# A change to a kernel

A Trainium2 kernel in Tile for eight cores. Each change is traced through the code before it is run; then its result is given, and at the end why.

## The inputs

From the reference program:

~~~python
kernel_name = 'mk_seq_preln_d1_jaxref_r8_eff347'
~~~

The reference program's inputs, by name, type and shape, before any split over the cores:

~~~text
L0_attn_x: bfloat16 [2, 1024, 128]
L0_attn_Wq: bfloat16 [128, 128]
L0_attn_bq: bfloat16 [128]
L0_attn_Wk: bfloat16 [128, 128]
L0_attn_bk: bfloat16 [128]
L0_attn_Wv: bfloat16 [128, 128]
L0_attn_bv: bfloat16 [128]
L0_attn_Wo: bfloat16 [128, 128]
L0_attn_bo: bfloat16 [128]
L0_ffn_ln1_w: bfloat16 [128]
L0_ffn_ln1_b: bfloat16 [128]
L0_ffn_ln2_w: bfloat16 [128]
L0_ffn_ln2_b: bfloat16 [128]
L0_ffn_smha_sim: bfloat16 [128, 8]
L0_ffn_smha_gates: bfloat16 [8]
L0_ffn_q_proj: bfloat16 [8, 128, 128]
L0_ffn_k_proj: bfloat16 [8, 128, 128]
L0_ffn_v_proj: bfloat16 [8, 128, 128]
L0_ffn_o_proj: bfloat16 [8, 128, 128]
L0_ffn_moe_sim: bfloat16 [128, 8]
L0_ffn_moe_gates: bfloat16 [8]
L0_ffn_w1: bfloat16 [8, 128, 128]
L0_ffn_w2: bfloat16 [8, 128, 128]
~~~

## The kernel

This version passes the check below.

~~~python
import concourse.bass as bass
from concourse import mybir
from concourse.libnrt import ArmIdentity, PhysicalAddress, get_dma_mask_from_physical
F32 = mybir.dt.float32
F16 = mybir.dt.float16
BF16 = mybir.dt.bfloat16
AF = mybir.ActivationFunctionType
ALU = mybir.AluOpType
AX = mybir.AxisListType
NEG = -1.0e30
NF0, NF1, NFA, NFB, NF2 = 7, 1, 1, 2, 1
NU = ((2, 384), (1, 512), (1, 128), (1, 512), (0, 0), (0, 0), (0, 0), (0, 0))
NG0, NG1, NG2, NG3 = 0, ((0, 0, 0), (0, 2, 4)), 6, 0
def input_shard_spec():
    return {"L0_attn_x": (None, ("core_a", "core_b", "hbm"), None)}
def bc(ap, axis, n):
    shape = list(ap.shape)
    shape.insert(axis, n)
    return ap.unsqueeze(axis).broadcast_to(shape)
def kernel(tc, ins, outs):
    nc = tc.nc
    V, S, P, T, SY = nc.vector, nc.scalar, nc.gpsimd, nc.tensor, nc.sync
    ET = mybir.EngineType
    out = outs[0]
    I = {k.replace("L0_", ""): v for k, v in ins.items()}
    x = I["attn_x"]
    with (
        tc.sbuf_pool(name="sb", bufs=1) as sb,
        tc.sbuf_pool(name="sg", bufs=5) as sgp,
        tc.psum_pool(name="ps", bufs=2) as psp,
        tc.psum_pool(name="pq", bufs=1) as pqp,
        tc.psum_pool(name="pa", bufs=1) as pap,
        tc.manual_schedule(engines={ET.PE, ET.DVE, ET.Activation, ET.Pool, ET.SP}),
    ):
        def mm():
            return psp.tile([128, 1024], F32, tag="mm", name="mm")
        turn = [0]
        def ms(dt=F32, w=None):
            w = turn[0] if w is None else w
            turn[0] = 1 - w
            return pqp.tile([128, 512 if dt == F32 else 1024], dt, tag="ms%d" % w, name="ms%d" % w)
        def tile(shape, dt, name):
            return sb.tile(shape, dt, name=name)
        acc0 = pap.tile([128, 512], F32, tag="acc0", name="acc0")
        acc1 = pap.tile([128, 512], F32, tag="acc1", name="acc1")
        acc = [acc0, acc1]
        xb = tile([128, 2, 128], BF16, "xb")
        SY.dma_start(out=xb[:], in_=x.rearrange("b p c -> p b c"))
        wraw = tile([128, 4, 128], BF16, "wraw")
        brow = tile([1, 4, 128], BF16, "brow")
        S.dma_start(out=wraw[:, 0, :], in_=I["attn_Wk"][:, :])
        SY.dma_start(out=wraw[:, 1, :], in_=I["attn_Wq"][:, :])
        S.dma_start(out=wraw[:, 2, :], in_=I["attn_Wv"][:, :])
        for i, n in enumerate(["attn_bk", "attn_bv", "attn_bq"]):
            SY.dma_start(out=brow[:, [0, 2, 1][i], :], in_=I[n][:].unsqueeze(0))
        SY.dma_start(out=wraw[:, 3, :], in_=I["attn_Wo"][:, :])
        gb = tile([128, 2, 8], BF16, "gb")
        SY.dma_start(out=gb[:, 0, :], in_=I["ffn_smha_gates"][:].partition_broadcast(128))
        SY.dma_start(out=gb[:, 1, :], in_=I["ffn_moe_gates"][:].partition_broadcast(128))
        simb = tile([128, 2, 8], BF16, "simb")
        SY.dma_start(out=simb[:, 0, :], in_=I["ffn_smha_sim"][:, :])
        SY.dma_start(out=simb[:, 1, :], in_=I["ffn_moe_sim"][:, :])
        SY.dma_start(out=brow[:, 3, :], in_=I["attn_bo"][:].unsqueeze(0))
        bocol = tile([128, 1], BF16, "bocol")
        SY.dma_start(out=bocol[:], in_=I["attn_bo"][:].unsqueeze(1))
        lnb = tile([128, 4], BF16, "lnb")
        lnB = tile([128, 4, 128], BF16, "lnB")
        LN = ["ffn_ln1_w", "ffn_ln1_b", "ffn_ln2_w", "ffn_ln2_b"]
        for i, n in enumerate(LN):
            SY.dma_start(out=lnb[:, i : i + 1], in_=I[n][:].unsqueeze(1))
        zb = tile([128, 512], BF16, "zb")
        V.memset(zb[:], 0.0)
        ones16 = tile([128, 128], F16, "ones16")
        P.memset(ones16[:], 1.0)
        onesb = tile([128, 128], BF16, "onesb")
        V.memset(onesb[:], 1.0)
        idf = tile([128, 128], F32, "idf")
        P.memset(idf[:], 0.0)
        P.affine_select(out=idf[:], in_=idf[:], compare_op=ALU.not_equal, fill=1.0, base=0,
                        pattern=[[-1, 128]], channel_multiplier=1)
        mh = tile([128, 16], F32, "mh")
        P.memset(mh[:], -0.5)
        phalf = tile([128, 2], F32, "phalf")
        P.memset(phalf[:], 0.5)
        vall = tile([128, 8 * 256 + 16], F16, "vall")
        P.memset(vall[:, 2048:2064], 0.0)
        wkq = tile([128, 2, 2, 256], BF16, "wkq")
        V.memset(wkq[:], 0.0)
        idb = tile([128, 128], BF16, "idb")
        V.tensor_copy(idb[:], idf[:])
        pm = tile([128, 2], F32, "pm")
        for par in range(2):
            V.tensor_reduce(out=pm[:, par : par + 1],
                            in_=idf[:].rearrange("p (a two s) -> p a two s", two=2, s=16)[:, :, par, :],
                            axis=AX.XY, op=ALU.add)
        wosel = tile([128, 2, 4, 128], BF16, "wosel")
        V.memset(wosel[:], 0.0)
        wosel2 = tile([128, 2, 128], BF16, "wosel2")
        V.memset(wosel2[:], 0.0)
        eps = tile([128, 2], F32, "eps")
        V.memset(eps[:, 0:1], 1e-5)
        V.memset(eps[:, 1:2], 1e-10)
        S.preload_act_table_set("natural_log_exp_and_others")
        def fill(n, w=512, dst=None):
            for _ in range(n):
                T.matmul((acc1 if dst is None else dst)[:, 0:w], lhsT=zb[:, 0:128], rhs=zb[:, 0:w], start=True, stop=True)
        fill(NF0)
        kall = [tile([128, 8, 128 + 4 * g], F16, "kall%d" % g) for g in range(2)]
        k2all = [tile([128, 8, 128], F16, "k2all%d" % b) for b in range(2)]
        v2all = [tile([128, 8, 128], F16, "v2all%d" % b) for b in range(2)]
        yall = [tile([64, 8, 256], BF16, "yall%d" % b) for b in range(2)]
        vall3 = vall[:, 0:2048].rearrange("p (r f) -> p r f", r=8)
        with tc.collective(replica_groups=[list(range(8))],
                           shared_outs=[vall3] + [t[:] for t in kall + k2all + v2all + yall], sems=9) as cc:
            s_v, *sx = cc.sems
            s_k2, s_v2, s_y, s_k = sx[0:2], sx[2:4], sx[4:6], sx[6:8]
            def bcast(dst, src, sem):
                cc.remote_dma_broadcast_einops(dst, src, remote_sem=sem, repeat="R p f -> S p R f")
                cc.wait_inc(sem, 16, acquire=[dst])
            def stats(src, mv, b, name):
                st = tile([128, 6], F32, name + "st%d" % b)
                V.bn_stats(st[:], src)
                return lambda: V.bn_aggr(mv[:, b, :], st[:])
            mv0 = tile([128, 2, 2], F32, "mv0")
            for ag in [stats(xb[:, b, :], mv0, b, "l0") for b in range(2)]:
                ag()
            r0l = tile([128, 2], F32, "r0l")
            S.activation(r0l[:], mv0[:, :, 1], AF.Ln, bias=eps[:, 0:1])
            r0 = tile([128, 2], F32, "r0")
            S.activation(r0[:], r0l[:], AF.Exp, scale=-0.5)
            rows = tile([128, 7, 128], BF16, "rows")
            V.memset(rows[:], 0.0)
            xn = tile([128, 2, 128], F32, "xn")
            for b in range(2):
                V.tensor_scalar(xn[:, b, :], xb[:, b, :], mv0[:, b, 0:1], r0[:, b : b + 1], ALU.subtract, ALU.mult)
            pwt = ms()
            for i in range(3):
                T.matmul(pwt[:, i * 128 : i * 128 + 128], lhsT=wraw[:, i, :], rhs=idb[:], start=True, stop=True)
            wv = tile([128, 2, 128], BF16, "wv")
            def padw(kq, b, sgn):
                S.mul(wkq[:, kq, b, :].rearrange("p (h bb d) -> p h bb d", h=16, bb=2)[:, :, b, :],
                      pwt[:, kq * 128 : kq * 128 + 128].rearrange("p (h d) -> p h d", h=16), sgn)
            padw(0, 0, 1.0)
            padw(0, 1, -1.0)
            S.copy(wv[:, 0, :], pwt[:, 256:384])
            S.mul(wv[:, 1, :], pwt[:, 256:384], -1.0)
            padw(1, 0, 1.0)
            padw(1, 1, 1.0)
            pts = [ms(), acc0]
            for b in range(2):
                T.transpose(pts[b][:, 0:128], xn[:, b, :], idf[:])
            fill(1, 256)
            prow = rows[:, 0:4, :].rearrange("p (kq a) c -> p kq (a c)", kq=2)
            def bias_row(kq):
                for b in range(2):
                    dst = prow[0:1, kq, :].rearrange("p (h bb d) -> p h bb d", h=16, bb=2)[:, :, b, :]
                    V.tensor_scalar(dst, brow[:, kq, :].rearrange("p (h d) -> p h d", h=16),
                                    -1.0 if (kq == 0 and b == 1) else 1.0, None, ALU.mult)
            bias_row(0)
            xh = tile([128, 2, 256], F16, "xh")
            hx = [xh[:, hl, :].rearrange("p (b q) -> p b q", b=2) for hl in range(2)]
            for b in range(2):
                V.tensor_copy(hx[0][:, b, :], pts[b][:, 0:128])
            for b in range(2):
                V.tensor_tensor(hx[1][:, b, :], pts[b][:, 0:128], hx[0][:, b, :], ALU.subtract)
            bias_row(1)
            vrow = rows[:, 4:6, :]
            V.tensor_copy(vrow[0:1, 0, :], brow[:, 2, :])
            V.tensor_scalar(vrow[0:1, 1, :], brow[:, 2, :], -1.0, None, ALU.mult)
            pf = mm()
            def proj(kq, g, o, f=0):
                T.matmul(o, lhsT=prow[:, kq, g * 128 : g * 128 + 128], rhs=onesb[:], start=True, stop=False)
                for hl in range(2):
                    for b in range(2):
                        T.matmul(o, lhsT=wkq[:, kq, b, g * 128 : g * 128 + 128], rhs=xh[:, hl, b * 128 : b * 128 + 128],
                                 start=False, stop=(b == 1 and hl == 1))
                        if f and hl == 0 and b == 0:
                            fill(1, f, pf)
            kmine = tile([128, 260], F16, "kmine")
            qm = tile([128, 2, 2, 128], F16, "qm")
            def queries(g):
                pq = ms(w=1)
                proj(1, g, pq[:, 0:128])
                for par in range(2):
                    V.tensor_scalar(qm[:, g, par, :], pq[:, 0:128], pm[:, par : par + 1], None, ALU.mult)
            wo16 = wraw[:, 3, :].rearrange("p (h d) -> p h d", d=8)
            for b in range(2):
                V.tensor_scalar(wosel[:, b].rearrange("p i (j s) -> p (i j) s", j=4)[:, :, b * 8 : b * 8 + 8],
                                wo16, 64.0, None, ALU.mult)
            wop = tile([128, 4, 2, 128], BF16, "wop")
            def wo_t(b, pwo):
                for i in range(4):
                    T.matmul(pwo[:, i * 128 : i * 128 + 128], lhsT=wosel[:, b, i, :], rhs=idb[:], start=True, stop=True)
                V.tensor_copy(wop[:, :, b, :], pwo[:].rearrange("p (i c) -> p i c", i=4))
            proj(0, 0, acc1[:, 0:128], 384)
            S.copy(kmine[:, 0:128], acc1[:, 0:128])
            bcast(kall[0][:], kmine[:, 0:128], s_k[0])
            S.preload_act_table(AF.Sigmoid)
            fill(1, 256, pf)
            queries(0)
            pv = ms(w=0)
            for b in range(2):
                o = pv[:, b * 128 : b * 128 + 128]
                T.matmul(o, lhsT=onesb[:], rhs=vrow[:, b, :], start=True, stop=False)
                for hl in range(2):
                    T.matmul(o, lhsT=xh[:, hl, b * 128 : b * 128 + 128], rhs=wv[:, b, :], start=False, stop=(hl == 1))
            vmine = tile([128, 256], F16, "vmine")
            V.tensor_copy(vmine[:].rearrange("p (h bb d) -> p bb h d", h=16, bb=2), pv[:, 0:256].rearrange("p (bb h d) -> p bb h d", bb=2, h=16))
            bcast(vall3, vmine[:], s_v)
            proj(0, 1, acc0[:, 0:128])
            for g in range(2):
                T.matmul(pv[:, 256 + g : 257 + g], lhsT=vmine[:, g * 128 : g * 128 + 128], rhs=ones16[:, 0:1], start=True, stop=True)
            V.tensor_copy(kmine[:, 128:256], acc0[:, 0:128])
            V.tensor_copy(kmine[:, 256:258], pv[:, 256:258])
            V.tensor_tensor(kmine[:, 258:260], pv[:, 256:258], kmine[:, 256:258], ALU.subtract)
            bcast(kall[1][:], kmine[:, 128:260], s_k[1])
            P.tensor_copy(lnB[0:1, 0, 0:1], kmine[0:1, 128:129])
            for i, n in enumerate(LN):
                SY.dma_start(out=lnB[:, i, :], in_=I[n][:].partition_broadcast(128))
            big = {}
            for n in ["ffn_k_proj", "ffn_q_proj", "ffn_v_proj", "ffn_o_proj", "ffn_w1", "ffn_w2"]:
                t = tile([128, 8, 128], BF16, n)
                SY.dma_start(out=t[:], in_=I[n].rearrange("e c h -> c e h"))
                big[n] = t
            kp, vp, qp, op, w1, w2 = (big[n] for n in ["ffn_k_proj", "ffn_v_proj", "ffn_q_proj", "ffn_o_proj", "ffn_w1", "ffn_w2"])
            sg = tile([128, 2, 8], F32, "sgt")
            S.activation(sg[:], gb[:], AF.Sigmoid)
            woc = tile([128, 2, 128], BF16, "woc")
            svh = tile([128, 2, 2, 128], F16, "svh")
            sigs = {}
            def score(u):
                i, rp = divmod(u, 4)
                g, hf = divmod(i, 2)
                pS = mm()
                pS4 = pS[:].rearrange("p (a k f) -> p a k f", a=2, k=2)
                for k in range(2):
                    for a in range(2):
                        rt = 2 * hf + a
                        T.matmul(pS4[:, a, k, :],
                                 lhsT=kall[g][32 * rt : 32 * rt + 32, 2 * rp + k, 0:128],
                                 rhs=qm[32 * rt : 32 * rt + 32, g, :, :].rearrange("p a q -> p (a q)"),
                                 start=True, stop=True)
                sig = sgp.tile([128, 2, 2, 2, 128], F16, tag="sig", name="sig")
                S.activation(sig[:].rearrange("p a k r q -> p (a k r q)"), pS[:], AF.Sigmoid)
                sigs[u] = sig
            def av(u):
                i, rp = divmod(u, 4)
                sig = sigs[u]
                for k in range(2):
                    for a in range(2):
                        for par in range(2):
                            j = a * 2 + par
                            h = 4 * i + j
                            r = 2 * rp + k
                            T.matmul(acc[i % 2][32 * j : 32 * j + 32, i // 2 * 128 : i // 2 * 128 + 128],
                                     lhsT=vall[:, r * 256 + h * 16 : r * 256 + h * 16 + 32],
                                     rhs=sig[:, a, k, par, :], start=False, stop=False,
                                     skip_group_check=True, tile_position=(0, 32 * j))
            oh = tile([128, 4, 2, 128], F16, "oh")
            def o_evac(i):
                src = acc[i % 2][:, i // 2 * 128 : i // 2 * 128 + 128]
                V.tensor_scalar(oh[:, i, 0, :], src, 1.0 / 64.0, None, ALU.mult)
                V.scalar_tensor_tensor(oh[:, i, 1, :], src, 1.0 / 64.0, oh[:, i, 0, :], ALU.mult, ALU.subtract)
            def o_proj(i):
                for hl in range(2):
                    for b in range(2):
                        T.matmul(px[b], lhsT=oh[:, i, hl, :], rhs=wop[:, i, b, :],
                                 start=False, stop=(i == 3 and hl == 1), skip_group_check=True)
            px = [a[:, 256:384] for a in acc]
            score(0)
            queries(1)
            score(1)
            for i in range(2):
                T.matmul(acc[i][:, 0:384], lhsT=zb[:, 0:128], rhs=zb[:, 0:384], start=True, stop=False, skip_group_check=True)
            V.tensor_copy(rows[0:1, 6, :], brow[:, 3, :])
            V.tensor_scalar(wosel2[:].rearrange("p g (h bb d) -> p (g h) bb d", bb=2, d=8)[:, :, 1, :],
                            wo16, 64.0, None, ALU.mult)
            xbT = tile([128, 256], BF16, "xbT")
            g3 = tile([128, 3, 9], BF16, "g3")
            gr = tile([128, 9], F32, "gr")
            wg = tile([128, 2, 90], F16, "wg")
            def gate1(o, n, l_, r_, start=False):
                T.matmul(pl1[:, o : o + n], lhsT=l_, rhs=r_, start=start, stop=False, skip_group_check=True)
            def gate_o(i):
                for hl in range(2):
                    for t in range(2 - hl):
                        gate1(0, 18, oh[:, i, hl, :], wg[:, t, i * 18 : i * 18 + 18])
            simf = tile([128, 16], F32, "simf")
            lnw = tile([128, 4], F32, "lnw")
            gc = tile([128, 2, 9], F32, "gc")
            FC = tile([128, 2, 8], F32, "FC")
            Csq = tile([128, 4], F32, "Csq")
            id16 = tile([128, 128], F16, "id16")
            negones = tile([128, 128], BF16, "negones")
            ones32 = tile([128, 128], F32, "ones32")
            sq32 = tile([128, 20], F32, "sq32")
            sim32 = tile([128, 16], F32, "sim32")
            V.memset(ones32[:], 1.0)
            V.tensor_copy(sim32[:], simb[:].rearrange("p a e -> p (a e)"))
            V.tensor_copy(lnw[:], lnb[:])
            V.tensor_tensor(sq32[:, 0:16], sim32[:], sim32[:], ALU.mult)
            V.tensor_tensor(sq32[:, 16:20], lnw[:], lnw[:], ALU.mult)
            pid = nc.partition_id()
            ctab = tile([128, 8], F32, "ctab")
            P.iota(ctab[:], pattern=[[128, 8]], base=0, channel_multiplier=0, allow_small_or_imprecise_dtypes=True)
            it1 = tile([128, 1024], F32, "it1")
            P.iota(it1[:], pattern=[[1, 1024]], base=0, channel_multiplier=-1, allow_small_or_imprecise_dtypes=True)
            it2 = tile([128, 1024], F32, "it2")
            P.iota(it2[:], pattern=[[128, 8], [-1, 128]], base=0, channel_multiplier=1, allow_small_or_imprecise_dtypes=True)
            for u in range(16):
                if u + 2 < 16:
                    score(u + 2)
                if u % 2 or u == 14:
                    for w in [u - 1, u] if 0 < u < 14 else [u]:
                        av(w)
                if u == 0:
                    ft = ms(w=0)
                    pxt = ms(w=1)
                    for b in range(2):
                        T.matmul(pxt[:, b * 128 : b * 128 + 128], lhsT=xb[:, b, :], rhs=idb[:], start=True, stop=True)
                    V.tensor_copy(xbT[:], pxt[:, 0:256])
                if u == 2:
                    pwc = ms(w=1)
                    T.matmul(pwc[:, 256:276], lhsT=ones32[:], rhs=sq32[:], start=True, stop=True)
                    for g in range(2):
                        T.matmul(pwc[:, g * 128 : g * 128 + 128], lhsT=wosel2[:, g, :], rhs=idb[:], start=True, stop=True)
                    simss = tile([128, 16], F32, "simss")
                    V.tensor_scalar(simss[:], pwc[:, 256:272], 1e-24, None, ALU.max)
                    simr = tile([128, 16], F32, "simr")
                    P.tensor_tensor(simr[:], simss[:], mh[:], ALU.pow)
                    V.tensor_copy(Csq[:], pwc[:, 272:276])
                    V.tensor_copy(woc[:].rearrange("p g c -> p (g c)"), pwc[:, 0:256])
                if u == 3:
                    o_evac(0)
                if u == 4:
                    wo_t(0, ms(w=1))
                    for b in range(2):
                        T.matmul(px[b], lhsT=idb[:], rhs=xb[:, b, :], start=False, stop=False, skip_group_check=True)
                        T.matmul(px[b], lhsT=onesb[:], rhs=rows[:, 6, :], start=False, stop=False, skip_group_check=True)
                if u == 5:
                    sv4 = tile([128, 4], F32, "sv4")
                    V.tensor_reduce(out=sv4[:], in_=kall[1][:, :, 128:132].rearrange("p r f -> p f r"), axis=AX.X, op=ALU.add)
                    svc = tile([128, 2], F32, "svc")
                    V.tensor_tensor(svc[:], sv4[:, 0:2], sv4[:, 2:4], ALU.add)
                    V.tensor_scalar(svc[:], svc[:], -1.0 / 64.0, None, ALU.mult)
                    svhc = tile([128, 2], F16, "svhc")
                    V.tensor_copy(svhc[:], svc[:])
                    svlc = tile([128, 2], F32, "svlc")
                    V.tensor_tensor(svlc[:], svc[:], svhc[:], ALU.subtract)
                    P.tensor_tensor(simf[:], sim32[:], simr[:], ALU.mult)
                    gw = tile([128, 2, 17], F32, "gw")
                    for w in range(2):
                        lw, lb = lnw[:, 2 * w : 2 * w + 1], lnw[:, 2 * w + 1 : 2 * w + 2]
                        P.tensor_scalar(gw[:, w, 0:8], simf[:, w * 8 : w * 8 + 8], lw, None, ALU.mult)
                        P.tensor_scalar(gw[:, w, 9:17], simf[:, w * 8 : w * 8 + 8], lb, None, ALU.mult)
                        P.tensor_scalar(gw[:, w, 8:9], lb, lw, 2.0, ALU.mult, ALU.mult)
                if u == 6:
                    wo_t(1, ms(w=1))
                if u == 7:
                    o_evac(1)
                    for g in range(2):
                        V.tensor_scalar(svh[:, 0, g, :], ones16[:], svhc[:, g : g + 1], None, ALU.mult)
                        V.tensor_scalar(svh[:, 1, g, :], ones16[:], svlc[:, g : g + 1], None, ALU.mult)
                if u == 8:
                    pm = ms(w=1)
                    pgm, pwg = pm[:, 64:98], pm[:, 128:308]
                    fill(1, 256, ft)
                    T.matmul(pgm, lhsT=ones32[:], rhs=gw[:].rearrange("p w e -> p (w e)"), start=True, stop=True)
                    o_proj(0)
                    pgm3 = pgm.rearrange("p (w e) -> p w e", w=2)
                    V.scalar_tensor_tensor(gc[:], pgm3[:, :, 0:9], -1.0 / 128.0, gw[:, :, 0:9], ALU.mult, ALU.add)
                    V.tensor_copy(FC[:], pgm3[:, :, 9:17])
                    V.tensor_copy(g3[:, 0, :], gc[:, 0, :])
                    V.tensor_tensor(gr[:], gc[:, 0, :], g3[:, 0, :], ALU.subtract)
                    V.tensor_copy(g3[:, 1, :], gr[:])
                    V.tensor_tensor(g3[:, 2, :], gr[:], g3[:, 1, :], ALU.subtract)
                if u == 9:
                    idfp = tile([128, 128], F32, "idfp")
                    P.tensor_copy(idfp[:].rearrange("p (i t) -> p i t", i=2), idf[:].rearrange("p (t i) -> p i t", i=2))
                    idbp = tile([128, 128], BF16, "idbp")
                    P.tensor_copy(idbp[:], idfp[:])
                    id16p = tile([128, 128], F16, "id16p")
                    P.tensor_copy(id16p[:], idfp[:])
                    cv = tile([128, 1], F32, "cv")
                    V.tensor_copy(cv[:], ctab[:, bass.ds(pid, 1)])
                    V.tensor_copy(id16[:], idf[:])
                    V.memset(negones[:], -1.0)
                if u == 10:
                    for k in range(10):
                        lw = wosel[:, k % 2, k // 2, :] if k < 8 else wosel2[:, k - 8, :]
                        T.matmul(pwg[:, k * 18 : k * 18 + 18], lhsT=lw, rhs=g3[:, 0:2, :].rearrange("p t e -> p (t e)"), start=True, stop=True)
                    for g in range(2):
                        for hl in range(2):
                            T.matmul(px[1], lhsT=svh[:, hl, g, :], rhs=woc[:, g, :], start=False, stop=False, skip_group_check=True)
                    pw4 = pwg.rearrange("p (k t e) -> p k t e", k=10, t=2)
                    wgl = tile([128, 10, 9], F32, "wgl")
                    V.tensor_copy(wgl[:], pw4[:, :, 1, :])
                    V.tensor_tensor(wgl[:], pw4[:, :, 0, :], wgl[:], ALU.add)
                    wg2 = wgl[:].rearrange("p k e -> p (k e)")
                    V.tensor_copy(wg[:, 0, :], wg2)
                    V.tensor_tensor(wg[:, 1, :], wg2, wg[:, 0, :], ALU.subtract)
                if u == 11:
                    o_evac(2)
                    mT = tile([128, 1024], BF16, "mT")
                    V.tensor_scalar(mT[:], it2[:], cv[:, 0:1], NEG, ALU.is_gt, ALU.mult)
                if u == 12:
                    pl1 = ms(w=1)
                    T.matmul(pl1[:, 0:18], lhsT=zb[:, 0:128], rhs=zb[:, 0:18], start=True, stop=False, skip_group_check=True)
                    gate_o(0)
                    gate_o(1)
                    o_proj(1)
                if u == 14:
                    o_proj(2)
                    for t in range(3):
                        gate1(0, 18, bocol[:, 0:1].broadcast_to([128, 128]), bc(g3[:, t, :], 1, 2))
                    for b in range(2):
                        for t in range(3):
                            gate1(b * 9, 9, xbT[:, b * 128 : b * 128 + 128], g3[:, t, :])
                    gate_o(2)
                    for g in range(2):
                        for hl in range(2):
                            for t in range(2 - hl):
                                gate1(9, 9, svh[:, hl, g, :], wg[:, t, 72 + g * 9 : 81 + g * 9])
                if u % 2 == 0:
                    fill(*NU[u // 2], ft)
            S.preload_act_table_set("natural_log_exp_and_others")
            o_evac(3)
            fill(NF2, 512, ft)
            o_proj(3)
            gate_o(3)
            def gating(xs, mv, which, nm, mid=None, post=None, pre=None, mid2_=None):
                m_ = lambda b: mv[:, b, 0:1]
                if which:
                    xT = tile([128, 2, 128], F32, nm + "xT")
                    pTs = [ms(), ms()]
                    for b in range(2):
                        T.transpose(pTs[b][:, 0:128], xs[:, b, :], idf[:])
                        S.copy(xT[:, b, :], pTs[b][:, 0:128])
                        fill(2 - 2 * b, 512, acc1)
                    pl = ms()
                    for b in range(2):
                        T.matmul(pl[:, b * 16 : b * 16 + 9], lhsT=xT[:, b, :], rhs=gc[:, which, :], start=True, stop=True)
                    pl3 = pl[:, 0:32].rearrange("p (b e) -> p b e", b=2)
                else:
                    pl3 = pl1[:, 0:18].rearrange("p (b e) -> p b e", b=2)
                    post(4)
                    fill(3, 512, acc1)
                lv = tile([128, 2], F32, nm + "lv")
                s = tile([128, 2], F32, nm + "s")
                r = tile([128, 2], F32, nm + "r")
                vs = 1.0 if which else 1.0 + 1e-5
                S.activation(lv[:], mv[:, :, 1], AF.Ln, scale=vs, bias=eps[:, 1 - which : 2 - which])
                S.activation(s[:], lv[:], AF.Exp, scale=0.5)
                xw = tile([128, 2, 128], F32, nm + "xw")
                vv = tile([128, 2], F32, nm + "vv")
                Cv = tile([128, 2], F32, nm + "Cv")
                qmin = tile([128, 2], F32, nm + "qmin")
                Aq = tile([128, 2], F32, nm + "Aq")
                scr = tile([128, 2, 128], BF16, nm + "scr")
                nn = tile([128, 2, 128], F16, nm + "nn")
                ds = tile([128, 2, 8], F32, nm + "ds")
                q = tile([128, 2], F32, nm + "q")
                def xw_(b):
                    V.scalar_tensor_tensor(xw[:, b, :], xs[:, b, :], m_(b), lnB[:, 2 * which, :], ALU.subtract, ALU.mult)
                    S.activation(scr[:, b, :], xw[:, b, :], AF.Square, accum_out=Aq[:, b : b + 1])
                S.activation(r[:], lv[:], AF.Exp, scale=-0.5)
                for b in range(2):
                    V.scalar_tensor_tensor(xw[:, b, :], xs[:, b, :], m_(b), lnB[:, 2 * which, :], ALU.subtract, ALU.mult)
                S.activation(scr[:, 0, :], xw[:, 0, :], AF.Square, accum_out=Aq[:, 0:1])
                V.tensor_scalar(vv[:], mv[:, :, 1], vs, 1e-5 if which else 1e-10, ALU.mult, ALU.add)
                nn_ = lambda b: V.tensor_scalar(nn[:, b, :], xw[:, b, :], r[:, b : b + 1], None, ALU.mult)
                S.mul(nn[:, 1, :], xw[:, 1, :], r[:, 1:2])
                norm = lambda: V.scalar_tensor_tensor(Cv[:], s[:], Csq[:, 2 * which + 1 : 2 * which + 2], pl3[:, :, 8], ALU.mult, ALU.add)
                if not which:
                    norm()
                V.tensor_tensor_reduce(out=scr[:, 1, :], in0=xw[:, 1, :], in1=xw[:, 1, :], scale=1.0, scalar=0.0,
                                       op0=ALU.mult, op1=ALU.add, accum_out=Aq[:, 1:2])
                V.tensor_scalar(qmin[:], vv[:], 1e-24, None, ALU.mult)
                if which:
                    norm()
                ds_ = lambda b: V.scalar_tensor_tensor(ds[:, b, :], FC[:, which, :], s[:, b : b + 1], pl3[:, b, 0:8], ALU.mult, ALU.add)
                if which:
                    nn_(0)
                for b in range(2):
                    V.scalar_tensor_tensor(q[:, b : b + 1], Cv[:, b : b + 1], s[:, b : b + 1], Aq[:, b : b + 1], ALU.mult, ALU.add)
                V.scalar_tensor_tensor(q[:], q[:], 0.0, qmin[:], ALU.add, ALU.max)
                if not which:
                    nn_(0)
                ds_(0)
                ds_(1)
                lq = tile([128, 2], F32, nm + "lq")
                G = tile([128, 2], F32, nm + "G")
                S.activation(lq[:], q[:], AF.Ln)
                S.activation(G[:], lq[:], AF.Exp, scale=-0.5)
                if which:
                    S.preload_act_table(AF.Gelu)
                pn = ms(F16)
                for b in [1, 0]:
                    fill(NG1[which][b], 512, acc1)
                    T.transpose(pn[:, b * 128 : b * 128 + 128], nn[:, b, :], id16[:])
                if which:
                    fill(2, 512, acc1)
                    pre[0]()
                nT = tile([128, 256], F16, nm + "nT")
                lb = lnw[:, 2 * which + 1 : 2 * which + 2]
                if which:
                    V.tensor_scalar(nT[:].rearrange("p (b i t) -> p b i t", b=2, i=2), pn[:, 0:256].rearrange("p (b t i) -> p b i t", b=2, i=2),
                                    lb, None, ALU.add)
                else:
                    S.activation(nT[:], pn[:, 0:256], AF.Identity, bias=lb)
                l = tile([128, 2, 8], F32, nm + "l")
                m8 = tile([128, 2, 8], F32, nm + "m8")
                for b in range(2):
                    V.scalar_tensor_tensor(l[:, b, :], ds[:, b, :], G[:, b : b + 1], sg[:, which, :], ALU.mult, ALU.subtract)
                for b in range(2):
                    V.max(m8[:, b, :], l[:, b, :])
                rl = tile([128, 2, 8], F32, nm + "rl")
                V.tensor_scalar(rl[:], l[:], 0.0, None, ALU.max)
                thr = tile([128, 2], F32, nm + "thr")
                V.scalar_tensor_tensor(thr[:], m8[:, :, 0], 0.0, m8[:, :, 1], ALU.is_le, ALU.mult)
                nd = tile([128, 2, 8], F32, nm + "nd")
                V.scalar_tensor_tensor(nd[:], bc(m8[:, :, 0], 2, 8), 0.0, rl[:], ALU.max, ALU.subtract)
                mk = tile([128, 2, 8], F32, nm + "mk")
                V.scalar_tensor_tensor(mk[:], l[:], 0.0, bc(thr[:], 2, 8), ALU.add, ALU.is_ge)
                ex = tile([128, 2, 8], F32, nm + "ex")
                S.activation(ex[:], nd[:], AF.Tanh if which else AF.Exp, scale=-0.5 if which else -1.0)
                if mid:
                    mid(nT)
                if mid2_:
                    mid2_(0)
                    mid2_(1)
                if which == 1:
                    dn = tile([128, 2, 8], F32, nm + "dn")
                    V.tensor_scalar(dn[:], ex[:], -1.0, 1.0, ALU.mult, ALU.add)
                    V.scalar_tensor_tensor(mk[:], ex[:], 1.0, mk[:], ALU.add, ALU.mult)
                    ex = dn
                    V.reciprocal(dn[:], dn[:])
                sm = tile([128, 2], F32, nm + "sm")
                em = tile([128, 2, 8], F16 if which else F32, nm + "em")
                if which:
                    V.scalar_tensor_tensor(em[:], mk[:], 1.0, ex[:], ALU.mult, ALU.mult)
                    V.tensor_reduce(out=sm[:], in_=em[:], axis=AX.X, op=ALU.add)
                else:
                    for b in range(2):
                        V.tensor_tensor_reduce(out=em[:, b, :], in0=ex[:, b, :], in1=mk[:, b, :], scale=1.0, scalar=0.0,
                                               op0=ALU.mult, op1=ALU.add, accum_out=sm[:, b : b + 1])
                V.reciprocal(sm[:], sm[:])
                rw = em
                if not which:
                    rw = tile([128, 2, 8], F16, nm + "rw")
                    V.scalar_tensor_tensor(rw[:], em[:], 1.0, bc(sm[:], 2, 8), ALU.mult, ALU.mult)
                fill(NG3 if which else NG2)
                pb = [[acc0, acc1], [ms(w=1), ms(w=0)][::-1]]
                for b in range(2):
                    for e in range(8) if which else [4, 5, 6, 7, 0, 1, 2, 3]:
                        o = pb[b][e // 4][:, e % 4 * 128 : e % 4 * 128 + 128]
                        T.matmul(o, lhsT=rw[:, b, e : e + 1].broadcast_to([128, 128]), rhs=(id16p if which else id16)[:], start=True, stop=True)
                if pre:
                    pre[1](sm)
                return nT, [[t[:].rearrange("p (e t) -> p e t", e=4) for t in tt] for tt in pb]
            mv1 = tile([128, 2, 2], F32, "mv1")
            x1 = tile([128, 2, 128], F32, "x1")
            ags = []
            for b in range(2):
                S.copy(x1[:, b, :], px[b])
                ags.append(stats(px[1 - b], mv1, 1 - b, "l1"))
            for ag in ags:
                ag()
            vz = tile([128, 2], F32, "vz")
            rz = tile([128, 2], F32, "rz")
            z = tile([128, 2, 128], F32, "z")
            def mid1(nT):
                V.tensor_scalar(vz[:], mv1[:, :, 1], 1e-5, None, ALU.add)
                P.tensor_tensor(rz[:], vz[:], mh[:, 0:2], ALU.pow)
                for b in range(2):
                    P.tensor_scalar(z[:, b, :], x1[:, b, :], mv1[:, b, 0:1], rz[:, b : b + 1], ALU.subtract, ALU.mult)
            pST = [mm(), mm()]
            mparts = [t[:, c * 512 : c * 512 + 512] for t in pST for c in range(2)]
            def masks(n):
                for _ in range(n):
                    o = mparts.pop()
                    c = len(mparts) % 2
                    T.matmul(o, lhsT=idb[:], rhs=mT[:, c * 512 : c * 512 + 512], start=True, stop=False, skip_group_check=True)
            nT16, pb = gating(x1, mv1, 0, "g1", mid1, masks)
            mrow = tile([128, 1024], F32, "mrow")
            V.tensor_scalar(mrow[:], it1[:], cv[:, 0:1], NEG, ALU.is_gt, ALU.mult)
            rwB = tile([128, 8, 256], F16, "rwB")
            ns = tile([128, 8, 256], F16, "ns")
            B = lambda b: slice(b * 128, b * 128 + 128)
            for b in range(2):
                S.copy(rwB[:, 4:8, B(b)], pb[b][1])
                V.tensor_tensor(ns[:, 0:4, B(b)], pb[b][0], bc(nT16[:, B(b)], 1, 4), ALU.mult)
                V.tensor_tensor(ns[:, 4:8, B(b)], rwB[:, 4:8, B(b)], bc(nT16[:, B(b)], 1, 4), ALU.mult)
            k2 = tile([128, 2, 128], F16, "k2")
            q2 = tile([128, 2, 128], F16, "q2")
            v2 = tile([128, 2, 128], F16, "v2")
            def pj(o, b, w, tok=False):
                for e in range(8):
                    l_, r_ = (ns[:, e, B(b)], w[:, e, :]) if tok else (w[:, e, :], ns[:, e, B(b)])
                    T.matmul(o, lhsT=l_, rhs=r_, start=(e == 0), stop=(e == 7))
            def vproj(b, pvv):
                pj(pvv[:, 0:128], b, vp, True)
                S.copy(v2[:, b, :], pvv[:, 0:128])
                bcast(v2all[b][:], v2[:, b, :], s_v2[b])
            def kproj(b, pk):
                pj(pk[:, 0:128], b, kp)
                S.copy(k2[:, b, :], pk[:, 0:128])
                bcast(k2all[b][:], k2[:, b, :], s_k2[b])
            def qproj(b, pq):
                pj(pq[:, 0:128], b, qp)
                V.tensor_copy(q2[:, b, :], pq[:, 0:128])
            S.copy(rwB[:, 0:4, B(0)], pb[0][0])
            kproj(0, acc1)
            qproj(0, ms(w=1))
            S.copy(rwB[:, 0:4, B(1)], pb[1][0])
            kproj(1, acc0)
            qproj(1, acc1)
            scale = 128.0 ** -0.5
            m = tile([128, 2, 2], F32, "m")
            dm = tile([128, 2, 128], BF16, "dm")
            scr = tile([128, 1024], BF16, "scr")
            p16 = tile([128, 2, 8, 128], F16, "p16")
            rd = tile([128, 2], F32, "rd")
            aT = tile([128, 256], F16, "aT")
            as_ = tile([128, 8, 256], F16, "as_")
            hs = tile([128, 2, 128], F32, "hs")
            mv2 = tile([128, 2, 2], F32, "mv2")
            def srow(b, ps):
                for c in range(2):
                    T.matmul(ps[c][:], lhsT=q2[:, b, :], rhs=k2all[b][:, 4 * c : 4 * c + 4, :], start=True, stop=True)
            def rmax(b, ps, c):
                V.tensor_tensor_reduce(out=scr[:, c * 512 : c * 512 + 512], in0=ps[c][:], in1=mrow[:, c * 512 : c * 512 + 512], scale=1.0,
                                       scalar=-3.0e38, op0=ALU.add, op1=ALU.max, accum_out=m[:, b, c : c + 1])
            def negmax(b):
                V.scalar_tensor_tensor(dm[:, b, :], m[:, b, 0:1].broadcast_to([128, 128]), m[:, b, 1:2], idb[:], ALU.max, ALU.mult)
            def st_part(b):
                for r in range(8):
                    T.matmul(pST[b][:, r * 128 : r * 128 + 128], lhsT=k2all[b][:, r, :], rhs=q2[:, b, :], start=False, stop=False, skip_group_check=True)
            def probs(b):
                for c in range(2):
                    T.matmul(pST[b][:, c * 512 : c * 512 + 512], lhsT=negones[:], rhs=bc(dm[:, b, :], 1, 4), start=False, stop=True, skip_group_check=True)
                for c in range(1 + b):
                    n = 8 // (1 + b)
                    S.activation(p16[:, b, c * n : c * n + n].rearrange("p r t -> p (r t)"), pST[b][:, c * n * 128 : (c + 1) * n * 128], AF.Exp, scale=scale)
            s0, s1 = [acc0, acc1], [ms(w=1), ms(w=0)]
            srow(0, s0)
            st_part(0)
            srow(1, s1)
            rmax(0, s0, 0)
            rmax(0, s0, 1)
            vproj(0, acc0)
            rmax(1, s1, 0)
            negmax(0)
            rmax(1, s1, 1)
            negmax(1)
            vproj(1, acc1)
            probs(0)
            st_part(1)
            probs(1)
            pa = [acc0, acc1]
            rd_ = lambda b: V.tensor_scalar(rd[:, b : b + 1], pds[b][:, 0:1], 1.0 / 64.0, None, ALU.mult)
            rec = lambda b: V.reciprocal(rd[:, b : b + 1], rd[:, b : b + 1])
            pds = []
            for b in range(2):
                for r in range(8):
                    T.matmul(pa[b][:, 0:128], lhsT=v2all[b][:, r, :], rhs=p16[:, b, r, :], start=(r == 0), stop=(r == 7))
                pd = ms()
                pds.append(pd)
                for r in range(8):
                    T.matmul(pd[:, 0:1], lhsT=p16[:, b, r, :], rhs=ones16[:, 0:1], start=(r == 0), stop=(r == 7))
                if b == 0:
                    V.tensor_scalar(aT[:, B(b)], pa[b][:, 0:128], 1.0 / 64.0, None, ALU.mult)
                else:
                    S.mul(aT[:, B(b)], pa[b][:, 0:128], 1.0 / 64.0)
                for h in range(2):
                    V.tensor_tensor(as_[:, 4 * h : 4 * h + 4, B(b)], rwB[:, 4 * h : 4 * h + 4, B(b)], bc(aT[:, B(b)], 1, 4), ALU.mult)
                    if b == 1 and h == 0:
                        rec(0)
                rd_(b)
            paos = []
            for b in range(2):
                pao = mm()
                paos.append(pao)
                for e in range(8):
                    T.matmul(pao[:, 0:128], lhsT=as_[:, e, B(b)], rhs=op[:, e, :], start=(e == 0), stop=(e == 7))
            hs_ = lambda b: V.scalar_tensor_tensor(hs[:, b, :], paos[b][:, 0:128], rd[:, b : b + 1], z[:, b, :], ALU.mult, ALU.add)
            hs_(0)
            rec(1)
            ags = [stats(hs[:, 0, :], mv2, 0, "l2")]
            hs_(1)
            ags.append(stats(hs[:, 1, :], mv2, 1, "l2"))
            for ag in ags:
                ag()
            base = tile([128, 2, 128], F32, "base")
            bh = tile([128, 2, 2, 128], BF16, "bh")
            g16 = tile([128, 8, 256], F16, "g16")
            gs = tile([128, 8, 256], F16, "gs")
            basep = tile([128, 2, 128], F32, "basep")
            rs = tile([128, 2], F32, "rs")
            pss = []
            def scales(sm):
                pss.append(mm())
                T.matmul(pss[0][:, 0:2], lhsT=idfp[:], rhs=sm[:], start=True, stop=True)
            prs = []
            def residual():
                pr = ms(w=1)
                prs.append(pr)
                for b in range(2):
                    for hl in range(2):
                        T.matmul(pr[:, b * 128 : b * 128 + 128], lhsT=idbp[:], rhs=bh[:, hl, b, :], start=(hl == 0), stop=(hl == 1))
            def residual_evac(b):
                V.tensor_copy(basep[:, b, :], prs[0][:, B(b)])
            def mid2(nT):
                phs = []
                for hf in range(2):
                    ph = mm()
                    for e4 in range(4):
                        T.matmul(ph[:, e4 * 256 : e4 * 256 + 256], lhsT=w1[:, hf * 4 + e4, :], rhs=nT[:], start=True, stop=True)
                    phs.append(ph)
                for hf in range(2):
                    S.activation(g16[:, hf * 4 : hf * 4 + 4, :].rearrange("p e t -> p (e t)"), phs[hf][:], AF.Gelu)
            P.tensor_tensor(base[:].rearrange("p b c -> p (b c)"), hs[:].rearrange("p b c -> p (b c)"), x1[:].rearrange("p b c -> p (b c)"), ALU.add)
            P.tensor_copy(bh[:, 0], base[:])
            P.tensor_tensor(bh[:, 1], base[:], bh[:, 0], ALU.subtract)
            _, pb = gating(hs, mv2, 1, "g2", mid2, pre=[residual, scales], mid2_=residual_evac)
            rwB2 = tile([128, 8, 128], F16, "rwB2")
            y = [tile([128, 128], BF16, "y%d" % b) for b in range(2)]
            pys = [mm(), mm()]
            for h in range(2):
                S.copy(rwB2[:, 4 * h : 4 * h + 4, :], pb[1][h])
            S.copy(rs[:], pss[0][:, 0:2])
            def down(b, es):
                for e in es:
                    T.matmul(pys[b][:, 0:128], lhsT=gs[:, e, B(b)], rhs=w2[:, e, :], start=(e == 0), stop=(e == 7))
            for b in range(2):
                for h in range(2):
                    e = slice(4 * h, 4 * h + 4)
                    V.tensor_tensor(gs[:, e, B(b)], rwB2[:, e, :] if b else pb[0][h], g16[:, e, B(b)], ALU.mult)
                    down(b, range(4 * h, 4 * h + 4))
            for k in range(2):
                V.scalar_tensor_tensor(y[k][:], pys[k][:, 0:128], rs[:, k : k + 1], basep[:, k, :], ALU.mult, ALU.add)
            for arm in tc.SwitchCoreId([mybir.EngineType.Pool, mybir.EngineType.SP]):
                chip = int(arm) % 128 // 8 * 8
                ranks = [ArmIdentity(arm.node_id_4 * 128 + chip + k, n=512).logical % 8 for k in range(8)]
                root = chip + ranks.index(0)
                pa = PhysicalAddress.from_phys(root, node_id=arm.node_id_4)
                mask = get_dma_mask_from_physical(int(arm) % 128, root)
                rank = arm.logical % 8
                for b in range(2):
                    for i in range(2):
                        cc.remote_dma(yall[b][:, rank, i * 128 : i * 128 + 128], y[b][64 * i : 64 * i + 64, :], remote_sem=s_y[b],
                                      pid=pa.pnc, routing_id=pa.rid, dma_engine_mask=mask)
                if rank == 0:
                    for b in range(2):
                        cc.wait_inc(s_y[b], 2 * sum(get_dma_mask_from_physical(chip + k, root).bit_count() for k in range(8)),
                                    acquire=[yall[b][:]])
                    for b in range(2):
                        SY.dma_start(out=out[b].rearrange("(r j i) c -> j r (i c)", r=8, i=2), in_=yall[b][:])
~~~

## The check

Each version is built for the chip and then run in the instruction-level simulator with its race detector on. The run must end, and the outputs must be finite and agree with the reference within bounds. A version can fail by a data race, a semaphore race, a deadlock, NaN or inf, wrong values, a read of memory that it has not written, or a refusal by the build. The simulator fills memory that was never written with NaN and refuses most reads of bytes that still belong to an earlier tile. Tile gives a tile its slot at its first write; tiles of one tag take their slots in the order in which the code first writes them, while other ready work may be reordered; a deadlock over slots is found when the kernel is built.

## Change 1, to the kernel above

~~~diff
--- before.py
+++ after.py
@@ -270,7 +270,7 @@
             score(0)
             queries(1)
             score(1)
-            for i in range(2):
+            for i in range(1):
                 T.matmul(acc[i][:, 0:384], lhsT=zb[:, 0:128], rhs=zb[:, 0:384], start=True, stop=False, skip_group_check=True)
             V.tensor_copy(rows[0:1, 6, :], brow[:, 3, :])
             V.tensor_scalar(wosel2[:].rearrange("p g (h bb d) -> p (g h) bb d", bb=2, d=8)[:, :, 1, :],
@@ -747,12 +747,12 @@
                 mask = get_dma_mask_from_physical(int(arm) % 128, root)
                 rank = arm.logical % 8
                 for b in range(2):
-                    for i in range(2):
+                    for i in range(1):
                         cc.remote_dma(yall[b][:, rank, i * 128 : i * 128 + 128], y[b][64 * i : 64 * i + 64, :], remote_sem=s_y[b],
                                       pid=pa.pnc, routing_id=pa.rid, dma_engine_mask=mask)
                 if rank == 0:
                     for b in range(2):
-                        cc.wait_inc(s_y[b], 2 * sum(get_dma_mask_from_physical(chip + k, root).bit_count() for k in range(8)),
+                        cc.wait_inc(s_y[b], sum(get_dma_mask_from_physical(chip + k, root).bit_count() for k in range(8)),
                                     acquire=[yall[b][:]])
                     for b in range(2):
                         SY.dma_start(out=out[b].rearrange("(r j i) c -> j r (i c)", r=8, i=2), in_=yall[b][:])
~~~

### Trace

1. The diff, hunk by hunk.
   - Hunk 1: the zeroing loop before the u-loop goes from `range(2)` to `range(1)`. It touches PSUM tiles `acc0` and `acc1`, columns 0:384. The matmul into `acc[1]` disappears.
   - Hunk 2a: the send loop over `i` goes from 2 trips to 1. It touches `yall[b]`, `y[b]`, and semaphores `s_y[b]`.
   - Hunk 2b: the `wait_inc` target on `s_y[b]` drops its factor of 2.

2. Hunk 1: who uses `acc1` afterwards? `av(u)` writes `acc[i % 2][32*j : 32*j+32, i//2*128 : ...]` with `start=False`. For u=0..3, i=0 selects acc0; for u=4..7, i=1 selects acc1 columns 0:128; for u=12..15, i=3 selects acc1 columns 128:256. `px[1]` is `acc1[:, 256:384]`, also written only with `start=False`. The removed matmul was the `start=True` that cleared the bank's bits and wrote zeros.

3. What lies in acc1 before that point? `fill(NF0)` with NF0=7 writes `acc1[:, 0:512]` with zeros, each `start=True`. The bits are then set on all 512 columns, data zero. Next, `proj(0, 0, acc1[:, 0:128], 384)`: its first matmul has `start=True`, onto columns 0:128. Its inner fill goes to `pf`, not acc1. By the PSUM page of the Trainium skill, that start clears the bits over the whole 2 KiB bank in all four quadrants and sets them only on columns 0:128. The remaining four matmuls accumulate there, leaving K for group 0 in columns 0:128 with bits set.

4. Does anything else start in acc1 between this proj and `av(4)`? `fill(1, 256, pf)` goes to pf; `proj(0, 1, acc0[:, 0:128])` goes to acc0; `queries` uses ms tiles; `score` uses mm tiles. In the u-loop, fills name `ft`. So none touches acc1.

5. Values for i=1. At u=5 the loop runs av(4) and av(5); the first matmul is `start=False` onto acc1 columns 0:128, whose bits are set, so it adds onto the leftover K projection. The sum after u=7 is K plus AV. `o_evac(1)` then takes `1/64` of it into `oh[:, 1]`. Columns 128:256 and 256:384 have clear bits, so their first writes overwrite and are right.

6. Size of the error. `vmine` and sigmoid are unscaled; the attention sum covers 1024 keys, and the K projection is a single order-of-weights value. After the 1/64 factor, `wop` carries a factor 64, so the K value enters the output projection at full scale for heads 4..7. It passes to `x1`, the gate logits, and every later layer, where top-2 choices can change. That is finite; the size relative to the bound depends on the unseen inputs, so this alone is probable rather than certain.

7. Hunk 2a by hand. With i only 0, each rank sends `y[b][0:64, :]` to `yall[b][:, rank, 0:128]`. Nothing sends `y[b][64:128, :]` to `yall[b][:, rank, 128:256]`. `yall[b]` is `[64, 8, 256]`; after eight ranks, columns 0:128 of every r are filled, columns 128:256 of none.

8. Hunk 2b. Do the increments still match the wait? Formerly two sends per b per rank gave `2 * sum(bit_count)`; now one send gives `sum`. The wait is met exactly, once all eight sends land. No hang and no early pass.

9. Is the missing half read? Root issues `SY.dma_start(out=out[b].rearrange("(r j i) c -> j r (i c)", r=8, i=2), in_=yall[b][:])`, which reads all 64 x 8 x 256 elements. No other line writes `yall`: its only mentions are the tile creation, `shared_outs`, the sends, the acquire and this read. `acquire=[yall[b][:]]` orders accesses but stores no bytes. So columns 128:256 are read without having been written, on every schedule; the simulator holds NaN there.

10. How does that surface? The DMA moves those bytes to `out`, odd tokens of each 128-row group. A refusal names never-written memory at the read; if bytes are merely copied, the output holds NaN. The check lists a read of unwritten memory as its own failure, and the simulator fills such memory with NaN rather than necessarily refusing. Either report comes from the same bytes, and it precedes the comparison with the reference.

11. Weighing. The K residue in acc1 gives finite wrong values, found only at comparison. The unwritten half of `yall` is certain and reaches the output as NaN or is stopped at the DMA read. The semaphore counts agree, and no shape changed, so neither a hang nor a build refusal is indicated. The forecast is failure through the never-written half of `yall`; reporting as NaN in the output is second to a report of the unwritten read.

Verdict before the run: it reads memory that it has not written, or goes out of bounds (chance of passing: 2 in 100).

### Result

The version read memory that it had not written, or went out of bounds.

~~~text
concourse.bass_interp.WorkerFailure: Worker process crashed during simulation: 1 (exit code 1)
Worker 1 raised RuntimeError: Attempt to read data for sbuf tensor yall0_184 (id: 33) accessed memory that's partially uninitialized
~~~

## Trying a fix

Step 9 found it: worker 1's "yall0_184 (id: 33) ... partially uninitialized" is `yall[0]`, half unsent. A repair that keeps the single counted send must carry all of `y[b]` in it. Step 5's K residue in `acc1` columns 0:128 is mended too, by moving that projection off the accumulated columns.

~~~diff
--- before.py
+++ after.py
@@ -109,5 +109,5 @@
         k2all = [tile([128, 8, 128], F16, "k2all%d" % b) for b in range(2)]
         v2all = [tile([128, 8, 128], F16, "v2all%d" % b) for b in range(2)]
-        yall = [tile([64, 8, 256], BF16, "yall%d" % b) for b in range(2)]
+        yall = [tile([128, 8, 128], BF16, "yall%d" % b) for b in range(2)]
         vall3 = vall[:, 0:2048].rearrange("p (r f) -> p r f", r=8)
         with tc.collective(replica_groups=[list(range(8))],
@@ -193,6 +193,6 @@
                     T.matmul(pwo[:, i * 128 : i * 128 + 128], lhsT=wosel[:, b, i, :], rhs=idb[:], start=True, stop=True)
                 V.tensor_copy(wop[:, :, b, :], pwo[:].rearrange("p (i c) -> p i c", i=4))
-            proj(0, 0, acc1[:, 0:128], 384)
-            S.copy(kmine[:, 0:128], acc1[:, 0:128])
+            proj(0, 0, acc1[:, 384:512], 384)
+            S.copy(kmine[:, 0:128], acc1[:, 384:512])
             bcast(kall[0][:], kmine[:, 0:128], s_k[0])
             S.preload_act_table(AF.Sigmoid)
@@ -748,7 +748,6 @@
                 rank = arm.logical % 8
                 for b in range(2):
-                    for i in range(1):
-                        cc.remote_dma(yall[b][:, rank, i * 128 : i * 128 + 128], y[b][64 * i : 64 * i + 64, :], remote_sem=s_y[b],
-                                      pid=pa.pnc, routing_id=pa.rid, dma_engine_mask=mask)
+                    cc.remote_dma(yall[b][:, rank, :], y[b][:], remote_sem=s_y[b],
+                                  pid=pa.pnc, routing_id=pa.rid, dma_engine_mask=mask)
                 if rank == 0:
                     for b in range(2):
@@ -756,3 +755,5 @@
                                     acquire=[yall[b][:]])
                     for b in range(2):
-                        SY.dma_start(out=out[b].rearrange("(r j i) c -> j r (i c)", r=8, i=2), in_=yall[b][:])
+                        for i in range(2):
+                            SY.dma_start(out=out[b].rearrange("(r j i) c -> i j r c", r=8, i=2)[i],
+                                         in_=yall[b][64 * i : 64 * i + 64, :, :])
~~~

One send per batch now fills all 128 partitions of its rank's slice, so the halved count covers every byte, and two stores place partitions 64*i+j at tokens 2*j+i. The `acc1` columns 0:384 hold only zeros from the fills before the attention sums begin, so adding or overwriting agrees. Remaining risks are the 128-partition remote send, the indexed output view and the written-bit rule; none looks likely to fail. Chance of passing: 87 in 100.

The patched version passed the check.

The run confirms that one 128-partition send per batch, with the smaller count, fills everything rank 0 reads; it was not run on a chip. The patch cures the unwritten half and keeps the single send and the single zeroing. It gives up the old `yall` layout and the one store per batch: rank 0 now issues four stores, not two. Moving the projection in `acc1` was not tested alone, so the run does not prove that it was needed.

## Why change 1 failed

A met count says that the announced increments arrived, not that they cover the buffer: as called in this kernel, `cc.wait_inc` only declares the gain, and this core's later reads and writes of the `acquire=` buffer wait for it. Before the change the second trip of the send loop wrote the other half of `yall`; after it nothing writes columns 128:256, and rank 0's store still reads them.

A second rule, read from the PSUM page of the Trainium skill and not isolated by a run, concerns `acc1`: a matmul without a start adds wherever the written-bit is set. The removed zeroing matmul had protected columns 0:128; the patch keeps the projection out of them.

A chip would be harmed as well: odd tokens of `out` would come from whatever bytes SBUF held there. That follows from the code; not run.

The trace in hindsight. The forecast was right, and steps 7 to 9 decided it. Step 3 goes from `fill(NF0)` straight to `proj(0, 0, ...)` and misses `fill(1, 256)`, which also starts in `acc1`, on columns 0:256; the projection's own start clears the bank's bits again, so its conclusion stands. Step 4's "none touches acc1" holds for starts only: at u = 4 the two `px[1]` matmuls write `acc1` columns 256:384 with `start=False`. Neither slip bears on the forecast.

The result settles step 10's doubt: the simulator refused the read instead of carrying NaN into `out`. Step 6's residue of K in `acc1` columns 0:128 was never reached by a comparison, so its size is not known. Step 6 rested partly on inputs that are not printed, and said so.

To carry over. When a loop of remote sends is shortened and its announced count is lowered to match, compare the bytes the remaining sends write with the bytes the later DMA reads.
